# A change to a kernel

A Trainium2 kernel in raw Bass. Each change is traced through the code before it is run; then its result is given, and at the end why.

## The inputs

From the reference program:

~~~python
kernel_name = 'mk_conv_preact_d4_conv_nchw384_r2_411509'
~~~

The reference program's inputs, by name, type and shape:

~~~text
x: float32 [16, 192, 32, 32]
L0_conv_qkv_w: float32 [576, 192]
L0_conv_proj_w: float32 [192, 192]
L0_conv_proj_b: float32 [192]
L1_conv_x_proj_weight: float32 [4, 38, 192]
L1_conv_dt_projs_weight: float32 [4, 192, 6]
L1_conv_dt_projs_bias: float32 [4, 192]
L1_conv_A_logs: float32 [768, 16]
L1_conv_Ds: float32 [768]
L1_conv_ln_weight: float32 [192]
L1_conv_ln_bias: float32 [192]
L2_conv_weight: float32 [192, 1, 3, 3]
L2_conv_bias: float32 [192]
L3_conv_in_proj_w: float32 [844, 192]
L3_conv_conv_w: float32 [448, 1, 3, 3]
L3_conv_conv_b: float32 [448]
L3_conv_dt_bias: float32 [12]
L3_conv_A_log: float32 [12]
L3_conv_D: float32 [12]
L3_conv_norm_w: float32 [384]
L3_conv_norm_b: float32 [384]
L3_conv_out_proj_w: float32 [192, 384]
~~~

## The kernel

This version passes the check below. Parts that the changes do not touch are left out, as marked.

~~~python
from contextlib import ExitStack
import concourse.bass as bass
from concourse import mybir
F32 = mybir.dt.float32
BF16 = mybir.dt.bfloat16
ALU = mybir.AluOpType
ACT = mybir.ActivationFunctionType
AX = mybir.AxisListType
B, C, H, W = 16, 192, 32, 32
L = H * W
HALF = 512
CT = [128, C - 128]
HEADS, DH = 6, 32
K, N, R = 4, 16, 6
TOP = 30
NH, HP, NS = 12, 32, 32
DI = NH * HP
ZT = DI // 128
Q = 128
NCH = L // Q
RP = 2 * 2 * N
STACK = 2 * 32 + 2 * NH
XDW = 2 * (2 * N + R)
RING = 3
PAD = H + 2
SOFTPLUS_LINEAR = 30.0
REPLACED = -3.0e38
def consts():
    import numpy as np
    ch = np.arange(C)
    same = (ch[:, None] // 6 == ch[None, :] // 6).astype(np.float32) / 6
    group = np.zeros((128, 2, 256), np.float32)
# ... lines 33 to 39 stand in the diff
    sel_head = np.zeros((STACK, DI), np.float32)
    for part in range(3):
        for sign in range(2):
            rows = 32 * part + NH * sign + h
            stack[rows, h] = 1
            stack[rows, NH + sign] = 1
        sel_head[32 * part + h] = h[:, None] == np.arange(DI)[None, :] // HP
    i = np.arange(128)
    return {
        "ident": np.eye(128, dtype=np.float32),
        "group": group,
        "ones": np.ones((128, 128), np.float32),
        "sel_y_": sel_y,
        "upper": (i[:, None] <= i[None, :]).astype(np.float32),
        "head_blocks": stack,
        "sel_head": sel_head,
        "mask": np.where(i[:, None] <= i[None, :], 0, -1e30).astype(np.float32),
    }
def build(nc, x, out, wqk, wv, wp, pb, xpw, dtw, dtb, alog, ds, lnw, lnb, cw, cb, wz, wx, wdt,
          mcw, mcb, dtb3, alog3, d3, nw, nb, wo, ident, group, ones, sel_y_, upper, head_blocks,
          sel_head, mask, n_batch=B, phases=4):
    ctx = ExitStack()
    with ctx:
        def sb(name, shape, dt=F32):
            return ctx.enter_context(nc.sbuf_tensor(name, shape, dt))
        sems = []
        def sem(name):
            s = ctx.enter_context(nc.semaphore(name))
            sems.append(s)
            return s
        c_ident = sb("c_ident", [128, 128])
        c_identb = sb("c_identb", [128, 128], BF16)
# ... lines 72 to 78 stand in the diff
        c_mask = sb("c_mask", [128, 128], BF16)
        w_qk = sb("w_qk", [128, 2, 3 * 128])
        w_v = sb("w_v", [128, 2, C])
        w_p = sb("w_p", [128, 2, 256])
        v_pb = sb("v_pb", [128, 2])
        w_xp = sb("w_xp", [128, 2, 2, XDW])
        w_dt = sb("w_dt", [128, 2, 3, 128])
        v_dtb = sb("v_dtb", [128, 6])
        v_na = sb("v_na", [128, K * 24])
        v_ds = sb("v_ds", [128, 2, K])
        v_dsum = sb("v_dsum", [128, 2])
        v_lnw = sb("v_lnw", [128, 2])
        v_lnb = sb("v_lnb", [128, 2])
        v_cw = sb("v_cw", [128, 2, 9])
# ... lines 93 to 104 left out
        w_o = sb("w_o", [128, ZT, C])
# ... lines 106 to 116 left out
        def area(shape, dt=F32):
            n = 1
            for s in shape:
                n *= s
            words = n if dt == F32 else (n + 1) // 2
            v = arena[:, used[0]:used[0] + words]
            used[0] += words
            assert used[0] <= WORDS, used[0]
            if dt != F32:
                v = v.bitcast(dt)
            if len(shape) > 1:
                names = "abcd"[:len(shape)]
                v = v.rearrange(f"p ({' '.join(names)}) -> p {' '.join(names)}",
                                **{n_: s for n_, s in zip(names[1:], shape[1:])})
            return v
        ps = [ctx.enter_context(nc.psum_tensor(f"ps{i}", [128, L], F32)) for i in range(4)]
        dt_d = nc.dram_tensor("scan_dt", [n_batch, K, C, L], F32).ap()
        du_d = nc.dram_tensor("scan_dtu", [n_batch, K, C, L], F32).ap()
        bc_d = nc.dram_tensor("scan_bc", [n_batch, 2, 2 * 2 * N, L], F32).ap()
# ... lines 136 to 141 left out
        s_al = sem("decay_rates_loaded")
        s_at = sem("decay_rates_turned")
        s_na = sem("decay_rates_in_rows")
# ... lines 145 to 147 left out
        with nc.Block() as block:
            loads = []
            def two(dst, src):
                loads.append((dst[0:128, 0], src[0:128]))
                loads.append((dst[0:64, 1], src[128:192]))
            loads += [(c_ident[:], ident), (c_group[:], group), (c_ones[:], ones), (sel_y[:], sel_y_),
# ... lines 154 to 157 left out
            two(w_p[:, :, 0:C], wp)
            two(w_p[:, :, C:256], wp[:, 128:C])
            two(v_pb, pb)
            loads.append((v_pb[64:128, 1], pb[128:192]))
            for g in range(2):
                for i in range(2):
                    at = 2 * N * i
                    two(w_xp[:, :, g, at:at + N], xpw[:, 2 * g, 16 * i:16 * i + N])
                    two(w_xp[:, :, g, at + N:at + 2 * N], xpw[:, 2 * g + 1, 16 * i:16 * i + N])
                    at = 2 * 2 * N + R * i
                    two(w_xp[:, :, g, at:at + R], xpw[:, 2 * g + i, 96:96 + R])
                    loads.append((w_dt[at:at + R, g, i, :], dtw[:, g + 2 * i, 0:128]))
                    loads.append((w_dt[at:at + R, g, 2, 64 * i:64 * i + 64], dtw[:, g + 2 * i, 128:C]))
                    loads.append((v_dtb[:, 3 * g + i], dtb[g + 2 * i, 0:128]))
                    loads.append((v_dtb[64 * i:64 * i + 64, 3 * g + 2], dtb[g + 2 * i, 128:C]))
            for k in range(K):
                loads.append((v_ds[0:128, 0, k], ds[k, 0:128]))
                loads.append((v_ds[0:64, 1, k], ds[k, 128:C]))
# ... lines 176 to 180 left out
            two(w_x, wx)
            two(w_dt3, wdt)
            for t in range(4):
                n = min(128, DI + 2 * NS - 128 * t)
                loads.append((v_mcw[0:n, t], mcw[128 * t:128 * t + n]))
                loads.append((v_mcb[0:n, t], mcb[128 * t:128 * t + n]))
            loads.append((v_mcbC[:], mcb[DI + NS:DI + 2 * NS]))
            loads.append((v_dtb3[:], dtb3.partition_broadcast(128)))
            loads.append((v_na3[:], alog3.partition_broadcast(128)))
            for h in range(NH):
                loads.append((v_d3[HP * (h % 4):HP * (h % 4) + HP, h // 4:h // 4 + 1],
                              d3[h:h + 1].partition_broadcast(HP)))
            for t in range(ZT):
                loads.append((v_nw[:, t], nw[128 * t:128 * t + 128]))
# ... lines 195 to 202 stand in the diff
                        dst = dst.unsqueeze(len(dst.shape))
                    if len(src.shape) < len(dst.shape):
                        src = src.unsqueeze(len(src.shape))
                    queue.dma_start(dst, src).then_inc(done, 16)
# ... lines 207 to 218 stand in the diff
                load(pool, sw, s_ld2)
            @block.scalar
            def _(act):
                act.wait_ge(s_wz, 1)
# ... lines 223 to 237 stand in the diff
                nc.vector.tensor_copy(c_mask[:], mask_f[:, :]).then_inc(s_w, 1)
                nc.vector.tensor_copy(c_selhead[:], selhead_f[0:STACK, :]).then_inc(s_w, 1)
                nc.vector.tensor_scalar(c_mean[:], c_ones[:], 1.0 / C, None, ALU.mult).then_inc(s_w, 1)
                nc.vector.memset(v_eps5[:], 1e-5).then_inc(s_w, 1)
                nc.vector.memset(g_mv[:], 0.0).then_inc(s_w, 1)
                for tap in range(9):
                    nc.vector.tensor_scalar(diag[:, tap, :], c_ident[0:64, 0:64], v_mcw[0:64, 3, tap:tap + 1],
                                            None, ALU.mult).then_inc(s_w, 1)
                for c, m in enumerate(CT):
                    nc.vector.reduce_sum(v_dsum[0:m, c:c + 1], v_ds[0:m, c, :], AX.X).then_inc(s_ds, 1)
                dve.wait_ge(s_we, 2)
                nc.vector.tensor_scalar(v_na[:], v_na[:], -1.0, None, ALU.mult).then_inc(s_w, 1)
                nc.vector.tensor_scalar(v_na3[:], v_na3[:], -1.0, None, ALU.mult).then_inc(s_w, 1)
        g_stat = sem("group_stats_ready")
# ... lines 252 to 256 left out
        def norm_stats(h, x_in=X):
            for t, n in enumerate(CT):
                nc.vector.bn_stats(g_st[0:n, t, h, :], x_in[0:n, t, HALF * h:HALF * h + HALF]).then_inc(g_dve, 1)
        def norm_dve(dve, u, writes, x_in=X, begun=False, room=None, rows_of=CT):
# ... lines 261 to 263 left out
            for t, n in enumerate(CT):
# ... lines 265 to 267 left out
            nc.vector.tensor_tensor(g_mv[:, :, 2], g_mv[:, :, 0], g_mv[:, :, 0], ALU.mult).then_inc(g_stat, 1)
# ... lines 269 to 273 left out
            nc.vector.tensor_tensor(g_t[:, :, 3], g_t[:, :, 0], g_t[:, :, 0], ALU.mult).then_inc(g_dve, 1)
# ... lines 275 to 281 left out
            for m in range(2):
                for t, n in enumerate(rows_of):
# ... lines 284 to 286 left out
                    nc.vector.tensor_scalar(dst[:, rows, :], src[:, rows, :], g_t[0:n, t, 0:1], g_t[0:n, t, 2:3],
                                            ALU.subtract, ALU.mult).then_inc(g_xn, 1)
        def norm_pe(pe, u):
            pe.wait_ge(g_stat, u + 1)
            for t in range(2):
                for s, m in enumerate(CT):
# ... lines 293 to 345 left out
        def attn_sp(sp):
            where = {"QM": QM, "QL": QL, "KM": KM, "KL": KL, "HI": HI, "MI": MI, "LO": LO}
            for t in range(PAIRS):
                for part, ready in (("HI", a_qkc), ("MI", a_mi), ("LO", a_lo)):
                    for k in range(2):
                        for h in (2 * t, 2 * t + 1):
                            i, r = place(h, k)
                            sp.wait_ge(ready, i + 1)
                            for dst, at, src in PARTS[k]:
                                if src == part:
                                    sp.dma_start(where[dst][DH * at:DH * at + DH, h, :],
# ... lines 357 to 364 left out
        def attn_pe(pe):
            def project(i, P):
                for h in range(2):
                    pe.wait_ge(g_xn, 2 * (h + 1))
                    for c, m in enumerate(CT):
# ... lines 370 to 372 left out
            def values(j):
                if j % 4 == 0:
                    pe.wait_ge(a_rs, j // 4 + 1)
                for c, m in enumerate(CT):
                    mm = nc.tensor.matmul(ps[j // 4][:, 256 * (j % 4):256 * (j % 4) + C],
# ... lines 378 to 452 left out
            for c, kk in enumerate(CT):
                for m in range(2):
                    pe.wait_ge(a_o, 4 * (PAIRS - 1) + (2 * m + 2 if c == 1 else 0))
                    for o, n in enumerate((128, 128)):
# ... lines 457 to 460 left out
        def attn_act(act):
            def high(i):
                act.wait_ge(a_qk, i + 1)
                nc.scalar.activation(HI[:, i, :], ps[i][:], ACT.Copy).then_inc(a_qkc, 1)
            def middle(i):
                act.wait_ge(a_rs, i + 1)
                nc.scalar.activation(MI[:, i, :], RS[:, i, :], ACT.Copy).then_inc(a_mi, 1)
# ... lines 468 to 471 left out
            for g in range(2):
                act.wait_ge(a_v, g + 1)
                nc.scalar.activation(V[:, 4 * g:4 * g + 4, :, 0:DH],
                                     ps[g][:].rearrange("p (j c) -> p j c", j=4)[:, :, 0:C].rearrange(
                                         "p j (h d) -> p j h d", d=DH), ACT.Copy).then_inc(a_vc, 1)
            def guard(t):
                act.wait_ge(a_r, t + 1)
                for e in range(2):
                    nc.scalar.activation(QL[2 * DH:REST, 2 * t + e, :], ps[3][64 * e + 32:64 * e + 33, :], ACT.Copy,
                                         scale=-1.0).then_inc(a_rc, 1)
            guard(0)
            for t in range(PAIRS):
                for j in range(NCH):
                    if NCH * t + j >= 2:
                        act.wait_ge(a_pv, NCH * t + j - 1)
                    for e in range(2):
                        act.wait_ge(a_st, 2 * (NCH * t + j) + e + 1)
                        nc.scalar.activation(PT[:, 2 * (j % 2) + e, :], ps[e][:], ACT.Exp, scale=DH ** -0.5).then_inc(a_e, 1)
# ... lines 490 to 496 left out
                nc.scalar.activation(OC[:, :], ps[2][:], ACT.Copy).then_inc(a_oc, 1)
        def attn_dve(dve, b):
# ... lines 499 to 501 left out
            def maxima(t, both):
                for i in range(2 * NCH * t, 2 * NCH * (t + 1)):
# ... lines 504 to 508 left out
                    if t == 2:
# ... lines 510 to 514 left out
                        if k in (2, 4):
                            dve.wait_ge(a_rd, k)
                            scale(0, k // 2 - 1)
# ... lines 518 to 525 left out
            for m in range(2):
                for o, n in enumerate((128, 128)):
# ... lines 528 to 536 left out
        def scale(t, m):
            cols = slice(HALF * m, HALF * m + HALF)
            for e in range(2):
                h, r = 2 * t + e, 64 * e
                nc.vector.tensor_tensor(OA[DH * (h % 4):DH * (h % 4) + DH, h // 4, cols], OC[r:r + 32, cols],
                                        RD[r + 32:r + 64, cols], ALU.mult).then_inc(a_o, 1)
        def divide(dve, t):
            dve.wait_ge(a_oc, t + 1)
            for m in range(2):
                invert(slice(HALF * m, HALF * m + HALF))
                dve.wait_ge(a_rd, 4 + 2 * (t - 1) + m + 1)
                scale(t, m)
        used[0] = 0
        XT = area([2, L])
        XD = area([2, L])
        DT = area([6, L])
        DU = area([6, L])
        Bb = area([K, L])
        Cb = area([K, L])
        dtr = area([RING, L])
        dur = area([RING, L])
        bu = area([2, L])
        hs = area([2, L])
        YA = area([2, L])
        hc = [DT[:, 0, :], DT[:, 1, :], DT[:, 2, :], DU[:, 0, :], DU[:, 1, :], DU[:, 2, :]]
        RSTD = bu[:, 0, :]
        m_t = sem("scan_transposed_ready")
        m_xd = sem("scan_xdbl_psum_ready")
        m_xc = sem("scan_xdbl_copied")
        m_dtp = sem("scan_dt_psum_ready")
        m_cl = sem("scan_dt_clamped")
        m_e = sem("scan_dt_exp")
        m_ln = sem("scan_dt_log")
        m_dt = sem("scan_dt_ready")
# ... lines 571 to 576 stand in the diff
        m_dul = [sem(f"scan_dtu_block_loaded_{i}") for i in range(RING)]
        m_bp = sem("scan_b_block_in_psum")
        m_da = sem("scan_decay")
        m_buv = sem("scan_input_by_vector")
        m_bup = sem("scan_input_by_pool")
        m_h = sem("scan_state")
        m_hc = sem("scan_product")
        m_y = sem("scan_products_summed")
        m_ev = sem("scan_group_taken")
        m_mu = sem("scan_mean_ready")
        m_ce = sem("scan_centred")
        m_sq = sem("scan_squares_ready")
        m_va = sem("scan_var_ready")
        m_sd = sem("scan_std_ready")
        m_rs = sem("scan_rstd_ready")
        m_n = sem("scan_normalised")
# ... lines 593 to 613 stand in the diff
            else:
                eng.wait_ge(m_buv, inputs_by_vector(i))
        DT_PS = (2, 3, 0, 1, 2, 3)
        def source(u):
            s, v = u // 3, u % 3
            return (XN, XT)[s][:, 0 if v < 2 else 1, :]
        def scan_pe(pe):
            for s in range(2):
                if s == 1:
                    pe.wait_ge(m_t, 2)
                for h in range(2):
                    if s == 0:
                        pe.wait_ge(g_xn, 4 + 2 * (h + 1))
                    for c, m in enumerate(CT):
# ... lines 628 to 631 left out
            for u in range(6):
                s, v = u // 3, u % 3
                pe.wait_ge(m_xc, (1, 1, 1, 2, 2, 2)[u])
                if u >= 4:
                    pe.wait_ge(m_dt, u - 3)
                for h in range(2):
                    mm = nc.tensor.matmul(ps[DT_PS[u]][:, HALF * h:HALF * h + HALF], w_dt[RP:XDW, s, v, :],
                                          XD[RP:XDW, s, HALF * h:HALF * h + HALF], start=True, stop=True)
                mm.then_inc(m_dtp, 1)
            pe.wait_ge(m_dt, 6)
            for n in range(NSTEP // BATCH):
                pe.wait_ge(m_hc, BATCH * (n + 1))
                g = STEPS[BATCH * n][0]
                if g > 0 and BATCH * n == GROUP_END[g - 1] + 1:
                    pe.wait_ge(m_ev, g)
                seen = {st[3] for st in STEPS[GROUP_END[g - 1] + 1 if g else 0:BATCH * n]}
# ... lines 648 to 654 stand in the diff
                        fresh.add(q)
                mm.then_inc(m_y, 1)
            for src, ready, each, done, P in ((YA, m_ev, 0, m_mu, ps[0]), (hs, m_sq, 2, m_va, ps[1])):
                for h in range(2):
                    pe.wait_ge(ready, 4 if src is YA else 2 + each * h)
                    for c, m in enumerate(CT):
                        mm = nc.tensor.matmul(P[:, HALF * h:HALF * h + HALF], c_mean[0:m, :],
# ... lines 662 to 670 stand in the diff
                    if v < 2:
                        sp.dma_start(dt_d[b, s + 2 * v, 0:128, :], DT[:, u, :]).then_inc(m_w[s], 16)
                    else:
                        for i in range(2):
                            sp.dma_start(dt_d[b, s + 2 * i, 128:C, :], DT[64 * i:64 * i + 64, u, :]).then_inc(m_w[s], 16)
                    if u % 2 == 0:
                        sp.wait_ge(m_dup, u // 2 + 1)
                    else:
                        sp.wait_ge(m_dud, u // 2 + 1)
                    if v < 2:
                        sp.dma_start(du_d[b, s + 2 * v, 0:128, :], DU[:, u, :]).then_inc(m_w[s], 16)
# ... lines 682 to 706 stand in the diff
                nc.scalar.activation(XT[:, c, :].rearrange("p (w h) -> p w h", h=H),
                                     XN[:, c, :].rearrange("p (h w) -> p w h", w=W), ACT.Copy).then_inc(m_t, 1)
            for s in range(2):
                act.wait_ge(m_xd, s + 1)
                nc.scalar.activation(XD[0:XDW, s, :], ps[s][0:XDW, :], ACT.Copy).then_inc(m_xc, 1)
            for u in range(6):
                act.wait_ge(m_cl, u + 1)
                nc.scalar.activation(DT[:, u, :], DT[:, u, :], ACT.Exp).then_inc(m_e, 1)
                act.wait_ge(m_e, u + 1)
# ... lines 716 to 733 stand in the diff
                    act.wait_ge(m_ce, 2 * h + c + 1)
                    nc.scalar.activation(hs[0:m, c, halves[h]], YA[0:m, c, halves[h]], ACT.Square).then_inc(m_sq, 1)
            for h in range(2):
                act.wait_ge(m_va, h + 1)
                nc.scalar.activation(RSTD[:, halves[h]], ps[1][:, halves[h]], ACT.Ln, bias=v_eps5[:]).then_inc(m_sd, 1)
            for h in range(2):
                act.wait_ge(m_sd, h + 1)
                nc.scalar.activation(RSTD[:, halves[h]], RSTD[:, halves[h]], ACT.Exp, scale=-0.5).then_inc(m_rs, 1)
            for h in range(2):
                for c, m in enumerate(CT):
                    act.wait_ge(m_n, 2 * h + c + 1)
                    nc.scalar.activation(YA[0:m, c, halves[h]], YA[0:m, c, halves[h]], ACT.Gelu, bias=v_lnb[0:m, c:c + 1],
                                         scale=v_lnw[0:m, c:c + 1]).then_inc(m_ge, 1)
        def scan_dve(dve):
# ... lines 748 to 755 left out
            def times_u(u):
                dve.wait_ge(m_dt, u + 1)
                nc.vector.tensor_tensor(DU[:, u, :], DT[:, u, :], source(u), ALU.mult).then_inc(m_dud, 1)
# ... lines 759 to 769 left out
            softplus(4)
            softplus(5)
            times_u(5)
            def taken(g):
                last = GROUP_END[g] // BATCH + 1
                dve.wait_ge(m_y, last)
                c = g % 2
                n = CT[c]
                if g < 2:
                    nc.vector.scalar_tensor_tensor(YA[0:n, c, :], XN[0:n, c, :], v_dsum[0:n, c:c + 1], ps[3][0:n, :],
                                                   ALU.mult, ALU.add).then_inc(m_ev, 1)
                else:
                    dve.wait_ge(m_ev, g - 1)
                    y = YA[0:n, c, :].rearrange("p (h w) -> p h w", w=W)
# ... lines 784 to 796 stand in the diff
                    dve.wait_ge(m_hc, i - 1)
                o = slice(None, None, -1) if k >= 2 else slice(None)
                nc.vector.tensor_tensor_scan(hs[:, i % 2, o], ps[2][:, o], bu[:, i % 2, o], 0.0, ALU.mult,
                                             ALU.add).then_inc(m_h, 1)
                for g_ in range(3):
                    if i == GROUP_END[g_] + 3:
                        taken(g_)
            taken(3)
            halves = [slice(HALF * h, HALF * h + HALF) for h in range(2)]
            for h in range(2):
                dve.wait_ge(m_mu, h + 1)
                for c, m in enumerate(CT):
                    nc.vector.tensor_tensor(YA[0:m, c, halves[h]], YA[0:m, c, halves[h]], ps[0][0:m, halves[h]],
                                            ALU.subtract).then_inc(m_ce, 1)
            for h in range(2):
                dve.wait_ge(m_rs, h + 1)
                for c, m in enumerate(CT):
                    dve.wait_ge(m_sq, 2 * h + c + 1)
                    nc.vector.tensor_tensor(YA[0:m, c, halves[h]], YA[0:m, c, halves[h]], RSTD[0:m, halves[h]],
                                            ALU.mult).then_inc(m_n, 1)
            for h in range(2):
                for c, m in enumerate(CT):
                    dve.wait_ge(m_ge, 2 * h + c + 1)
                    nc.vector.tensor_tensor(X[0:m, c, halves[h]], X[0:m, c, halves[h]], YA[0:m, c, halves[h]],
                                            ALU.add).then_inc(m_x, 1)
                if h == 0:
                    dve.wait_ge(m_x, 2)
                    norm_stats(0)
        def scan_pool(pool):
            for u in (0, 2, 4):
                pool.wait_ge(m_dt, u + 1)
                if u >= 3:
# ... lines 829 to 849 stand in the diff
        S = [area([2, L]) for _ in range(2)]
        M8 = area([2, 5, 8])
        XPv = XP.rearrange("p t (h w) -> p t h w", w=PAD)
        k_z = sem("conv_border_cleared")
        k_cd = sem("conv_taps_ready")
        k_s = sem("conv_psum_ready")
        k_sc = sem("conv_scores_ready")
        k_m = sem("topk_steps")
        k_x = sem("conv_added")
        def conv_pe(pe):
            pe.wait_ge(g_xn, 12)
            pe.wait_ge(k_z, 1)
            pe.wait_ge(k_cd, 9)
            for h in range(2):
# ... lines 864 to 872 left out
        def conv_pool(pool):
            pool.wait_ge(m_y, NSTEP // BATCH)
            pool.wait_ge(m_ev, 4)
            pool.memset(XP[:, :, :], 0.0).then_inc(k_z, 1)
            for tap in range(9):
                pool.tensor_scalar(CD[:, tap, :], c_ident[:], v_cw[:, 0, tap:tap + 1], 1.0,
                                   ALU.mult, ALU.mult).then_inc(k_cd, 1)
        def conv_dve(dve):
# ... lines 881 to 888 left out
            step(nc.vector.tensor_scalar(acc, XPv[0:64, 1, 0:H, 0:W], v_cw[0:64, 1, 0:1], v_cb[0:64, 1:2],
                                         ALU.mult, ALU.add))
            for tap in range(1, 9):
                step(nc.vector.scalar_tensor_tensor(acc, XPv[0:64, 1, tap // 3:tap // 3 + H, tap % 3:tap % 3 + W],
                                                    v_cw[0:64, 1, tap:tap + 1], acc, ALU.mult, ALU.add))
            for t, n in ((1, CT[1]), (0, CT[0])):
# ... lines 895 to 903 left out
                step(nc.vector.scalar_tensor_tensor(
                    S[1][0:n, t, :].rearrange("p (h w) -> p h w", w=W), S[0][0:n, t, :].rearrange("p (h w) -> p h w", w=W),
                    REPLACED, XPv[0:n, t, 1:1 + H, 1:1 + W], ALU.is_equal, ALU.mult))
# ... lines 907 to 1000 left out
        def mix_pe(pe):
            def project(s):
# ... lines 1003 to 1007 left out
                for h in range(2):
                    pe.wait_ge(g_xn, 12 + 2 * (h + 1))
                    for c, m in enumerate(CT):
# ... lines 1011 to 1013 left out
            for s in range(5):
                project(s)
                if s == 2:
                    for j in range(NCH):
                        for c, m in enumerate(CT):
# ... lines 1019 to 1048 left out
            def exponents(c):
# ... lines 1050 to 1054 left out
                for g in range(3):
# ... lines 1056 to 1058 left out
                    mm = nc.tensor.matmul(P, c_identb[:], c_mask[:].unsqueeze(1).to_broadcast([128, 4, Q]),
# ... lines 1060 to 1069 left out
            def out_proj(h):
                if h == 0:
                    pe.wait_ge(b_exc, NCH)
                for t in range(ZT):
                    pe.wait_ge(b_gz, ZT * h + t + 1)
                    for o, n in enumerate(CT):
# ... lines 1076 to 1085 left out
            for c in range(NCH):
# ... lines 1087 to 1116 left out
                if c < NCH // 2:
                    if c >= 1:
                        pe.wait_ge(b_zhc, c)
                    for k, m in enumerate(CT):
# ... lines 1121 to 1132 left out
        def mix_act(act):
            act.wait_ge(b_z, 2)
            def projected(s):
# ... lines 1136 to 1138 left out
                if i < 4:
                    nc.scalar.activation(CPv[0:n, i, 1:1 + H, 1:1 + W], ps[p][0:n, :].rearrange(
                        "p (h w) -> p h w", w=W), ACT.Copy).then_inc(b_zc, 1)
                else:
                    nc.scalar.activation(Z[:, i - 4, :], ps[p][:], ACT.Copy).then_inc(b_zc, 1)
# ... lines 1144 to 1146 left out
            nc.scalar.activation(e_t[:, :], e_t[:, :], ACT.Exp).then_inc(b_d3, 1)
# ... lines 1148 to 1151 left out
            nc.scalar.activation(csp[0:STACK, :], ps[2][0:STACK, :], ACT.Copy).then_inc(b_hi, 1)
            act.wait_ge(b_res, 1)
            nc.scalar.activation(csp[32:64, :], csres[32:64, :], ACT.Copy).then_inc(b_mid, 1)
            nc.scalar.activation(csmid[64:STACK, :], csres[64:STACK, :], ACT.Copy).then_inc(b_mid, 1)
# ... lines 1156 to 1165 left out
            nc.scalar.activation(dte[:, :], dte[:, :], ACT.Exp).then_inc(b_dec, 1)
            nc.scalar.activation(dec[:, :], dec[:, :], ACT.Exp).then_inc(b_dec, 1)
            def decays(c):
# ... lines 1169 to 1171 left out
                nc.scalar.activation(EX[:, c % 2, 0:L], ps[0][:], ACT.Exp)
                nc.scalar.activation(EX[:, c % 2, L:L + HALF], ps[1][:, 0:HALF], ACT.Exp).then_inc(b_exc, 1)
# ... lines 1174 to 1178 left out
            def scale(h):
# ... lines 1180 to 1182 left out
                nc.scalar.activation(rs[:, :], ps[1][:, HALF:L], ACT.Ln, bias=v_eps5[:], scale=C / DI).then_inc(b_sd, 1)
                act.wait_ge(b_sd, 2 * h + 1)
                nc.scalar.activation(rs[:, :], rs[:, :], ACT.Exp, scale=-0.5).then_inc(b_sd, 1)
            decays(0)
            for c in range(NCH):
# ... lines 1188 to 1190 left out
                nc.scalar.activation(ECS[:, c % 2, :], ps[3][:, HALF:HALF + DI], ACT.Exp).then_inc(b_ec, 1)
                if c + 1 < NCH:
                    decays(c + 1)
                if 1 <= c <= NCH // 2:
                    act.wait_ge(b_zh, c)
                    nc.scalar.activation(Z[:, 1 + (c - 1) // 2, half((c - 1) % 2)], ps[1][:, HALF:L],
                                         ACT.Copy).then_inc(b_zhc, 1)
                if c == NCH // 2 + 1:
                    squares(0)
                if c == NCH // 2 + 2:
                    scale(0)
            squares(1)
            scale(1)
        def blocks(eng, c, done):
            eng.tensor_tensor(csb[0:STACK, c % 2, :].rearrange("p (h q) -> p h q", q=Q),
                              csi[0:STACK, tokens(c)].unsqueeze(1).to_broadcast([STACK, NH, Q]),
                              c_heads[:, 0:NH].unsqueeze(2).to_broadcast([STACK, NH, Q]), ALU.mult).then_inc(done, 1)
        def image_rows(t, lo, hi, tap):
            return CPv[:, t, lo + tap // 3:hi + tap // 3, tap % 3:tap % 3 + W]
        def convolve(t, taps, lo=0):
            dve = nc.vector
            acc = XC[:, t, :].rearrange("p (h w) -> p h w", w=W)[:, lo:H, :]
            for tap in taps:
                src, w = image_rows(t, lo, H, tap), v_mcw[:, t, tap:tap + 1]
                if tap == 0:
                    dve.tensor_scalar(acc, src, w, None, ALU.mult).then_inc(b_tap, 1)
                else:
                    dve.wait_ge(b_tap, 8 * t + tap)
                    dve.scalar_tensor_tensor(acc, src, w, acc, ALU.mult, ALU.add).then_inc(
                        b_xv if tap == 8 else b_tap, 1)
        def convolve_pool(pool):
            acc = XC[:, 2, :].rearrange("p (h w) -> p h w", w=W)[:, 0:POOL_ROWS, :]
            for tap in range(9):
# ... lines 1224 to 1226 left out
                pool.tensor_scalar(dst, image_rows(2, 0, POOL_ROWS, tap), v_mcw[:, 2, tap:tap + 1], 1.0,
                                   ALU.mult, ALU.mult).then_inc(b_xm, 1)
# ... lines 1229 to 1233 left out
        def mix_dve(dve):
            def heads(v):
                return v.unsqueeze(2).to_broadcast([v.shape[0], NH, HP])
# ... lines 1237 to 1239 left out
            bias = v_dtb3[:].unsqueeze(1).to_broadcast([128, NCH, NH])
# ... lines 1241 to 1250 left out
            na = v_na3[:].unsqueeze(1).to_broadcast([128, NCH, NH])
            da3 = dAT.rearrange("p (c h) -> p c h", h=NH)
            nc.vector.tensor_tensor(da3, dtT[:, :, :], na, ALU.mult).then_inc(b_da, 1)
            dve.wait_ge(b_da, 1)
            dve.wait_ge(b_z, 3)
            for sign in range(2):
                for p in range(3):
                    at = 32 * p + NH * sign
                    nc.vector.tensor_scalar(dAR[:, :, at:at + NH], da3, 1.0 - 2.0 * sign, None,
                                            ALU.mult).then_inc(b_da, 1)
# ... lines 1261 to 1272 left out
            for dst, own, ones_ in ((csi, NH, NH + 1), (csl, NH + 1, NH)):
                nc.vector.tensor_scalar(dst[0:STACK, :], csp[0:STACK, :], c_heads[:, own:own + 1],
                                        c_heads[:, ones_:ones_ + 1], ALU.mult, ALU.add).then_inc(b_st, 1)
# ... lines 1276 to 1279 left out
            def scaled_x(c):
# ... lines 1281 to 1284 left out
                nc.vector.tensor_tensor(XDT[:, c % 2, :].rearrange("p (h q) -> p h q", q=HP),
                                        ps[3][:, 0:DI].rearrange("p (h q) -> p h q", q=HP), heads(dtT[:, c, :]),
                                        ALU.mult).then_inc(b_xdt, 1)
            def attention(c):
# ... lines 1289 to 1291 left out
                nc.vector.tensor_tensor(att, att, ps[3][:, DI:DI + Q].unsqueeze(1).to_broadcast([128, NH, Q]),
                                        ALU.mult).then_inc(b_att, 1)
            def centre(h):
                y = Y[:, :, half(h)]
                dve.wait_ge(b_mu, h + 1)
                nc.vector.scalar_tensor_tensor(y, ps[1][:, HALF:L].unsqueeze(1).to_broadcast([128, ZT, HALF]),
                                               -C / DI, y, ALU.mult, ALU.add).then_inc(b_ce, 1)
            def finish(h):
                dve.wait_ge(b_sd, 2 * h + 2)
                dve.wait_ge(b_sq, h + 1)
                for t in range(ZT + 1):
                    if t < ZT:
                        y = Y[:, t, half(h)]
                        nc.vector.scalar_tensor_tensor(y, y, v_nw[:, t:t + 1], rs[:, :], ALU.mult,
                                                       ALU.mult).then_inc(b_n, 1)
                    if t >= 1:
                        y = Y[:, t - 1, half(h)]
                        dve.wait_ge(b_n, ZT * h + t)
                        nc.vector.scalar_tensor_tensor(y, y, v_nb[:, t - 1:t], Z[:, t - 1, half(h)], ALU.add,
                                                       ALU.mult).then_inc(b_gz, 1)
            def added(h):
                for o, n in enumerate(CT):
# ... lines 1314 to 1318 left out
            for c in range(NCH):
                if c >= 1:
                    dve.wait_ge(b_pr, c)
                nc.vector.tensor_tensor(st_t[0:32, :].rearrange("p (h q) -> p h q", q=HP),
                                        prev[0:32, c % 2, :].rearrange("p (h q) -> p h q", q=HP),
                                        heads(dec[0:32, NH * c:NH * c + NH]), ALU.mult).then_inc(b_pd, 1)
                dve.wait_ge(b_ec, c + 1)
                nc.vector.tensor_tensor(t1[:, :], ps[2][:, 0:DI], ECS[:, c % 2, :], ALU.mult).then_inc(b_y1, 1)
# ... lines 1327 to 1340 left out
                for t in range(ZT):
                    y = Y[:, t, tokens(c)]
                    ins = nc.vector.scalar_tensor_tensor(y, XC[:, t, tokens(c)], v_d3[:, t:t + 1], y, ALU.mult, ALU.add)
# ... lines 1344 to 1354 left out
        def mix_pool(pool):
# ... lines 1356 to 1363 left out
            for c in range(NCH):
# ... lines 1365 to 1371 left out
                pool.tensor_tensor(XW[:, c % 2, :].rearrange("p (h q) -> p h q", q=HP),
                                   XDT[:, c % 2, :].rearrange("p (h q) -> p h q", q=HP),
                                   dte[:, NH * c:NH * c + NH].unsqueeze(2).to_broadcast([128, NH, HP]),
                                   ALU.mult).then_inc(b_xw, 1)
        done, dones = [(a_x, 4), (m_x, 4), (k_x, 2), (b_x, 4)][phases - 1]
        with nc.Block() as block:
            @block.sync
            def _(sp):
                for c, m in enumerate(CT):
                    sp.dma_start(XI[0:m, c, :], x[0, 128 * c:128 * c + m, :]).then_inc(s_x, 16)
                sp.dma_start(XI[64:128, 1, :], x[0, 128:C, :]).then_inc(s_x, 16)
                sp.sem_inc(s_out, 1)
        with nc.Fori(0, n_batch) as b:
            with nc.Block() as block:
                @block.sync
                def _(sp):
                    attn_sp(sp)
                    sp.wait_ge(a_x, 4)
                    for c, m in enumerate(CT):
                        sp.dma_start(XI[0:m, c, :], x[b + 1, 128 * c:128 * c + m, :]).then_inc(s_x, 16)
                    sp.dma_start(XI[64:128, 1, :], x[b + 1, 128:C, :]).then_inc(s_x, 16)
# ... lines 1393 to 1395 left out
                    for c, m in enumerate(CT):
                        sp.dma_start(out[b, 128 * c:128 * c + m, :], X[0:m, c, :]).then_inc(s_out, 16)
                @block.tensor
                def _(pe):
# ... lines 1400 to 1412 left out
                def _(act):
# ... lines 1414 to 1425 left out
                def _(dve):
# ... lines 1427 to 1442 left out
                def _(pool):
# ... lines 1444 to 1451 left out
            for i, s in enumerate(sems):
                engines[i % len(engines)].sem_clear(s)
            nc.all_engine_barrier()
        with nc.Block() as block:
            @block.sync
            def _(sp):
                sp.wait_ge(s_x, 48 * (n_batch + 1))
                sp.wait_ge(s_out, 32 * n_batch + 1)
def layout(inp):
    import numpy as np
    f = {k: np.ascontiguousarray(v) for k, v in inp.items()}
    wqkv = f["L0_conv_qkv_w"].T
    def stacks(xp):
        o = np.zeros((C, K, 102), xp.dtype)
        for s in range(K):
            g, j = s // 2, s % 2
            for part in range(3):
                for i in range(2):
                    at = 32 * part + 16 * i
                    o[:, s, at:at + N] = xp[:, g + 2 * i, R + N * j:R + N * j + N]
# ... lines 1472 to 1475 left out
    d = {
        "x": np.concatenate([f["x"], f["x"][:1]]).reshape(B + 1, C, L),
        "wqk": np.concatenate([wqkv[:, :128], wqkv[:, C:C + 128], wqkv[:, 128:C], wqkv[:, C + 128:2 * C]], 1), "wv": wqkv[:, 2 * C:],
# ... lines 1479 to 1481 left out
        "dtb": f["L1_conv_dt_projs_bias"], "alog": f["L1_conv_A_logs"].reshape(K, C, N),
        "ds": f["L1_conv_Ds"].reshape(K, C), "lnw": f["L1_conv_ln_weight"], "lnb": f["L1_conv_ln_bias"],
        "cw": f["L2_conv_weight"].reshape(C, 9), "cb": f["L2_conv_bias"],
# ... lines 1485 to 1489 left out
    return {k: np.ascontiguousarray(v) for k, v in d.items()}
def kernel(**inputs):
    import numpy as np
# ... lines 1493 to 1499 left out
    args["out"] = nc.dram_tensor("out_x", (B, C, L), F32, kind="ExternalOutput").ap()
    build(nc, **args)
    r = run_bass_kernel_spmd(nc, [arrays], core_ids=[0])
    return r.results[0]["out_x"].reshape(B, C, H, W)
~~~

## The check

Each version is built for the chip and then run in the instruction-level simulator with its race detector on. The run must end, and the outputs must be finite and agree with the reference within bounds. A version can fail by a data race, a semaphore race, a deadlock, NaN or inf, wrong values, a read of memory that it has not written, or a refusal by the build. The simulator fills memory that was never written with NaN and refuses most reads of bytes that still belong to an earlier tile.

## Change 1, to the kernel above

~~~diff
--- before.py
+++ after.py
@@ -33,7 +33,7 @@
     group[:, 0, :C] = same[:128]
     group[:64, 1, :C] = same[128:]
     group[:, :, C:] = group[:, :, 128:C]
-    sel_y = (np.arange(128)[:, None, None] % 8 + 8 * np.arange(4)[None, :, None]
+    sel_y = (np.arange(128)[:, None, None] // 8 + 16 * np.arange(2)[None, :, None]
              == np.arange(32)[None, None, :]).astype(np.float32)
     h = np.arange(NH)
     stack = np.zeros((STACK, NH + 2), np.float32)
@@ -72,7 +72,7 @@
         c_group = sb("c_group", [128, 2, 256])
         c_ones = sb("c_ones", [128, 128])
         c_mean = sb("c_mean", [128, 128])
-        sel_y = sb("sel_y", [128, 4, 32])
+        sel_y = sb("sel_y", [128, 2, 32])
         c_upper = sb("c_upper", [128, 128])
         c_heads = sb("c_heads", [STACK, NH + 2])
         c_selhead = sb("c_selhead", [STACK, DI], BF16)
@@ -195,8 +195,8 @@
                 loads.append((v_nb[:, t], nb[128 * t:128 * t + 128]))
                 loads.append((w_o[:, t], wo[128 * t:128 * t + 128]))
             hw, hw2, sw = loads[0::3], loads[1::3], loads[2::3]
-            alog_f = area([K, C // 8, N])
-            alog_t = area([N, K * C // 8])
+            alog_f = area([K, C // 16, N])
+            alog_t = area([8, 2 * K * C // 16])
             def load(queue, part, done):
                 for dst, src in part:
                     if len(dst.shape) < len(src.shape):
@@ -207,12 +207,12 @@
             @block.sync
             def _(sp):
                 for k in range(K):
-                    sp.dma_start(alog_f[0:8, k], alog[k].rearrange("(j d) n -> d j n", d=8)).then_inc(s_al, 16)
+                    sp.dma_start(alog_f[0:16, k], alog[k].rearrange("(j d) n -> d j n", d=16)).then_inc(s_al, 16)
                 sp.wait_ge(s_wz, 1)
                 load(sp, hw, s_ld)
-                sp.wait_ge(s_at, 1)
-                for n in range(N):
-                    sp.dma_start(v_na[8 * n:8 * n + 8, :], alog_t[0:8, n, :]).then_inc(s_na, 16)
+                sp.wait_ge(s_at, 2)
+                for d in range(16):
+                    sp.dma_start(v_na[8 * d:8 * d + 8, :], alog_t[d:d + 1, :, :]).then_inc(s_na, 16)
             @block.gpsimd
             def _(pool):
                 pool.wait_ge(s_wz, 1)
@@ -223,15 +223,17 @@
                 load(act, hw2, s_ld)
                 act.wait_ge(s_ld, 16 * (len(hw) + len(hw2)))
                 act.wait_ge(s_ld2, 16 * len(sw))
-                act.wait_ge(s_na, 16 * N)
+                act.wait_ge(s_na, 16 * 16)
                 nc.scalar.activation(v_na[:], v_na[:], ACT.Exp).then_inc(s_we, 1)
                 nc.scalar.activation(v_na3[:], v_na3[:], ACT.Exp).then_inc(s_we, 1)
             @block.vector
             def _(dve):
                 nc.vector.memset(w_dt[RP:XDW, :, :, :], 0.0).then_inc(s_wz, 1)
                 dve.wait_ge(s_al, 16 * K)
-                nc.vector.tensor_copy(alog_t[0:8].rearrange("d n m -> d m n"),
-                                      alog_f[0:8].rearrange("d k j n -> d (k j) n")).then_inc(s_at, 1)
+                for f in range(2):
+                    nc.vector.tensor_copy(alog_t[0:16].rearrange("d n (m f) -> d m f n", f=2)[:, :, f, :],
+                                          alog_f[0:16].rearrange("d k j (f n) -> d (k j) f n", f=2)[:, :, f, :]).then_inc(
+                                              s_at, 1)
                 dve.wait_ge(s_ld, 16 * (len(hw) + len(hw2)))
                 dve.wait_ge(s_ld2, 16 * len(sw))
                 nc.vector.tensor_copy(c_identb[:], c_ident[:]).then_inc(s_w, 1)
@@ -571,6 +573,7 @@
         m_dup = sem("scan_dtu_ready_by_pool")
         m_dud = sem("scan_dtu_ready_by_vector")
         m_w = [sem(f"scan_rows_in_dram_{s}") for s in range(2)]
+        m_bw = [sem(f"scan_b_and_c_in_dram_{s}") for s in range(2)]
         m_bl = [sem(f"scan_b_block_loaded_{k}") for k in range(K)]
         m_cl_ = [sem(f"scan_c_block_loaded_{k}") for k in range(K)]
         m_dtl = [sem(f"scan_dt_block_loaded_{i}") for i in range(RING)]
@@ -593,21 +596,29 @@
         m_ge = sem("scan_gelu_ready")
         m_x = sem("scan_added")
         STEPS = []
+        RUNS = []
         for g, (s, c) in enumerate(((0, 0), (0, 1), (1, 0), (1, 1))):
-            for r in range(4):
-                for k in (s, s + 2):
+            for k in (s, s + 2):
+                RUNS.append((len(STEPS), k))
+                for r in range(2):
                     for q in range(4 if c == 0 else 2):
-                        STEPS.append((g, k, 16 * c + 4 * q + r, q, r))
+                        for f in range(2):
+                            STEPS.append((g, k, 8 * c + 2 * q + r, q, r, f))
         NSTEP = len(STEPS)
         GROUP_END = [max(i for i, st in enumerate(STEPS) if st[0] == g) for g in range(4)]
         BATCH = 4
         NHC = len(hc)
         def on_pool(i):
-            return i % 3 == 2
+            return i % 3 == 0
         def inputs_by_pool(i):
             return sum(on_pool(j) for j in range(i + 1))
         def inputs_by_vector(i):
             return i + 1 - inputs_by_pool(i)
+        def wait_inputs(eng, i):
+            if inputs_by_pool(i):
+                eng.wait_ge(m_bup, inputs_by_pool(i))
+            if inputs_by_vector(i):
+                eng.wait_ge(m_buv, inputs_by_vector(i))
         def wait_input(eng, i):
             if on_pool(i):
                 eng.wait_ge(m_bup, inputs_by_pool(i))
@@ -648,7 +659,7 @@
                 for h in range(2):
                     fresh = set(seen)
                     for i in range(BATCH * n, BATCH * n + BATCH):
-                        _, _, _, q, r = STEPS[i]
+                        _, _, _, q, r, _ = STEPS[i]
                         mm = nc.tensor.matmul(ps[3][32 * q:32 * q + 32, HALF * h:HALF * h + HALF], sel_y[:, r, :],
                                               hc[i % NHC][:, HALF * h:HALF * h + HALF], start=q not in fresh,
                                               stop=not any(st[0] == g and st[3] == q for st in STEPS[i + 1:]))
@@ -662,9 +673,24 @@
                                               src[0:m, c, HALF * h:HALF * h + HALF], start=(c == 0), stop=(c == 1))
                     mm.then_inc(done, 1)
         def scan_sp(sp, b):
+            def blocks_of(s, k):
+                if s == 1:
+                    last = RUNS[2 + k // 2 + 1][0] - 1
+                    wait_inputs(sp, last)
+                    sp.wait_ge(m_bp, 2 * (3 + k // 2))
+                for f in range(2):
+                    at = 2 * N * (k // 2) + 8 * f
+                    sp.dma_start(Bb[:, 2 * (k // 2) + f, :], bc_d[b, s, at:at + 8, :].unsqueeze(0).to_broadcast(
+                        [16, 8, L])).then_inc(m_bl[k], 16)
+                if s == 1:
+                    sp.wait_ge(m_hc, last + 1)
+                for f in range(2):
+                    at = 2 * N * (k // 2) + N + 8 * f
+                    sp.dma_start(Cb[:, 2 * (k // 2) + f, :], bc_d[b, s, at:at + 8, :].unsqueeze(0).to_broadcast(
+                        [16, 8, L])).then_inc(m_cl_[k], 16)
             for s in range(2):
                 sp.wait_ge(m_xc, s + 1)
-                sp.dma_start(bc_d[b, s, :, :], XD[0:RP, s, :]).then_inc(m_w[s], 16)
+                sp.dma_start(bc_d[b, s, :, :], XD[0:RP, s, :]).then_inc(m_bw[s], 16)
                 for v in range(3):
                     u = 3 * s + v
                     sp.wait_ge(m_dt, u + 1)
@@ -682,25 +708,29 @@
                     else:
                         for i in range(2):
                             sp.dma_start(du_d[b, s + 2 * i, 128:C, :], DU[64 * i:64 * i + 64, u, :]).then_inc(m_w[s], 16)
-            for i in range(NSTEP):
-                g, k, j, _, _ = STEPS[i]
-                s = g // 2
+                    if u == 0:
+                        sp.wait_ge(m_bw[0], 16)
+                        blocks_of(0, 0)
+                    if u == 1:
+                        blocks_of(0, 2)
+            for i in range(0, NSTEP, 2):
+                g, k, j, _, _, _ = STEPS[i]
+                s, m = g // 2, i // 2
+                if i == GROUP_END[1] + 1 - 8 + 2:
+                    sp.wait_ge(m_bw[1], 16)
+                    blocks_of(1, 1)
+                if i == GROUP_END[1] + 1 + 2:
+                    blocks_of(1, 3)
                 if i in (0, GROUP_END[1] + 1):
-                    sp.wait_ge(m_w[s], 9 * 16)
-                    for d in (s, s + 2):
-                        at = 2 * N * (d // 2)
-                        sp.dma_start(Bb[:, d, :], bc_d[b, s, at:at + N, :].unsqueeze(1).to_broadcast(
-                            [N, 8, L])).then_inc(m_bl[d], 16)
-                        sp.dma_start(Cb[:, d, :], bc_d[b, s, at + N:at + 2 * N, :].unsqueeze(1).to_broadcast(
-                            [N, 8, L])).then_inc(m_cl_[d], 16)
-                if i >= RING:
-                    sp.wait_ge(m_da, i - RING + 1)
-                sp.dma_start(dtr[:, i % RING, :], dt_d[b, k, 8 * j:8 * j + 8, :].unsqueeze(0).to_broadcast(
-                    [N, 8, L])).then_inc(m_dtl[i % RING], 16)
-                if i >= RING:
-                    wait_input(sp, i - RING)
-                sp.dma_start(dur[:, i % RING, :], du_d[b, k, 8 * j:8 * j + 8, :].unsqueeze(0).to_broadcast(
-                    [N, 8, L])).then_inc(m_dul[i % RING], 16)
+                    sp.wait_ge(m_w[s], 8 * 16)
+                if m >= RING:
+                    sp.wait_ge(m_da, i - 2 * RING + 2)
+                sp.dma_start(dtr[:, m % RING, :], dt_d[b, k, 16 * j:16 * j + 16, :].unsqueeze(1).to_broadcast(
+                    [16, 8, L])).then_inc(m_dtl[m % RING], 16)
+                if m >= RING:
+                    wait_inputs(sp, i - 2 * RING + 1)
+                sp.dma_start(dur[:, m % RING, :], du_d[b, k, 16 * j:16 * j + 16, :].unsqueeze(1).to_broadcast(
+                    [16, 8, L])).then_inc(m_dul[m % RING], 16)
         def scan_act(act):
             for c in range(2):
                 act.wait_ge(g_xn, 7 + c)
@@ -716,18 +746,19 @@
                 nc.scalar.activation(DT[:, u, :], DT[:, u, :], ACT.Ln, bias=1.0).then_inc(m_ln, 1)
             act.wait_ge(m_dt, 6)
             for i in range(NSTEP):
-                g, k, j, _, _ = STEPS[i]
-                if i in (0, GROUP_END[1] + 1):
-                    if i:
-                        act.wait_ge(m_buv, inputs_by_vector(i - 1))
-                    for e, d in enumerate((g // 2, g // 2 + 2)):
-                        act.wait_ge(m_bl[d], 16)
-                        nc.scalar.activation(ps[e][:], Bb[:, d, :], ACT.Copy).then_inc(m_bp, 1)
-                act.wait_ge(m_dtl[i % RING], 16 * (i // RING + 1))
+                g, k, j, _, _, f = STEPS[i]
+                if i in [r[0] for r in RUNS]:
+                    act.wait_ge(m_bl[k], 32)
+                    for e in range(2):
+                        if i:
+                            wait_inputs(act, i - 2 + e)
+                        nc.scalar.activation(ps[e][:], Bb[:, 2 * (k // 2) + e, :], ACT.Copy).then_inc(m_bp, 1)
+                act.wait_ge(m_dtl[i // 2 % RING], 16 * (i // 2 // RING + 1))
                 if i:
                     act.wait_ge(m_h, i)
-                nc.scalar.activation(ps[2][:], dtr[:, i % RING, :], ACT.Exp,
-                                     scale=v_na[:, 24 * k + j:24 * k + j + 1]).then_inc(m_da, 1)
+                at = 24 * k + 2 * j + f
+                nc.scalar.activation(ps[2][:], dtr[:, i // 2 % RING, :], ACT.Exp,
+                                     scale=v_na[:, at:at + 1]).then_inc(m_da, 1)
             halves = [slice(HALF * h, HALF * h + HALF) for h in range(2)]
             for h in range(2):
                 for c, m in enumerate(CT):
@@ -784,13 +815,13 @@
                     nc.vector.tensor_tensor(y, y, ps[3][0:n, :].rearrange("p (w h) -> p h w", h=H),
                                             ALU.add).then_inc(m_ev, 1)
             for i in range(NSTEP):
-                g, k, j, _, _ = STEPS[i]
+                g, k, j, _, _, f = STEPS[i]
                 if i >= 2:
                     dve.wait_ge(m_h, i - 1)
                 if not on_pool(i):
-                    dve.wait_ge(m_dul[i % RING], 16 * (i // RING + 1))
-                    dve.wait_ge(m_bp, 2 * (g // 2) + k // 2 + 1)
-                    nc.vector.tensor_tensor(bu[:, i % 2, :], dur[:, i % RING, :], ps[k // 2][:], ALU.mult).then_inc(m_buv, 1)
+                    dve.wait_ge(m_dul[i // 2 % RING], 16 * (i // 2 // RING + 1))
+                    dve.wait_ge(m_bp, 2 * (2 * g + k // 2) + f + 1)
+                    nc.vector.tensor_tensor(bu[:, i % 2, :], dur[:, i // 2 % RING, :], ps[f][:], ALU.mult).then_inc(m_buv, 1)
                 wait_input(dve, i)
                 dve.wait_ge(m_da, i + 1)
                 if i >= 2:
@@ -829,21 +860,23 @@
                     pool.wait_ge(m_t, 2)
                 pool.tensor_tensor(DU[:, u, :], DT[:, u, :], source(u), ALU.mult).then_inc(m_dup, 1)
             def state_input(i):
-                _, k, _, _, _ = STEPS[i]
-                pool.wait_ge(m_dul[i % RING], 16 * (i // RING + 1))
-                pool.wait_ge(m_bl[k], 16)
+                _, k, _, _, _, f = STEPS[i]
+                pool.wait_ge(m_dul[i // 2 % RING], 16 * (i // 2 // RING + 1))
+                pool.wait_ge(m_bl[k], 32)
                 if i >= 2:
                     pool.wait_ge(m_h, i - 1)
-                pool.tensor_tensor(bu[:, i % 2, :], dur[:, i % RING, :], Bb[:, k, :], ALU.mult).then_inc(m_bup, 1)
+                pool.tensor_tensor(bu[:, i % 2, :], dur[:, i // 2 % RING, :], Bb[:, 2 * (k // 2) + f, :], ALU.mult).then_inc(m_bup, 1)
             for i in range(NSTEP):
-                _, k, _, _, _ = STEPS[i]
+                _, k, _, _, _, f = STEPS[i]
+                if i == 0:
+                    state_input(0)
                 if i + 1 < NSTEP and on_pool(i + 1):
                     state_input(i + 1)
-                pool.wait_ge(m_cl_[k], 16)
+                pool.wait_ge(m_cl_[k], 32)
                 pool.wait_ge(m_h, i + 1)
                 if i >= NHC:
                     pool.wait_ge(m_y, (i - NHC) // BATCH + 1)
-                pool.tensor_tensor(hc[i % NHC], hs[:, i % 2, :], Cb[:, k, :], ALU.mult).then_inc(m_hc, 1)
+                pool.tensor_tensor(hc[i % NHC], hs[:, i % 2, :], Cb[:, 2 * (k // 2) + f, :], ALU.mult).then_inc(m_hc, 1)
         used[0] = 0
         XP = area([2, PAD * PAD])
         CD = area([9, 128])
~~~

### Trace

1. Hunks in order.
- `sel_y` becomes `[128, 2, 32]`, selecting on `p // 8 + 16 * r`; its tile shrinks to match.
- `alog_f` is `[K, 12, 16]` on 16 partitions; `alog_t` is `[8, 96]` per partition; 16 DMAs fill `v_na`; `s_at` target is 2 and `s_na` target is 256.
- `m_bw` (two semaphores) is added.
- `STEPS` gains `f`, `RUNS` is new, `on_pool` becomes `i % 3 == 0`, and `wait_inputs` is new.
- PE unpacks six fields.
- SP: `blocks_of`, early B/C loads, `m_w` target 8*16, and one dtr/dur load per two steps.
- Act: copies B into `ps[0]`/`ps[1]` per run.
- DVE and Pool: index by `f`, slot `i // 2 % RING`, and `m_bl`/`m_cl_` targets of 32.

2. Layout. Partition p = 8d + n', with d 0..15 and n' 0..7. dtr and dur use `.unsqueeze(1).to_broadcast([16, 8, L])`, so row d is repeated over 8 partitions. Bb and Cb use `.unsqueeze(0)`, so state 8f+n' is repeated over 16 groups. `sel_y` sums p//8 = d into column d+16r. With j = 8c+2q+r, channel 16j+d is 128c+32q+16r+d, which is PSUM row 32q+16r+d. The largest j is 8+2+1 = 11, giving rows 176..191 of 192. These agree.

3. Are the decay rates in the same order? The destination view `d n (m f) -> d m f n` at f is [16,48,8]; the source `(k j) f n` at f is [16,48,8]. Entry (d,n,2m+f) with m = 12k+j gives column 24k+2j+f, which is Act's `at = 24 * k + 2 * j + f`. Then `alog_t[d:d+1, :, :]` (1x8x96, one partition) goes to `v_na[8d:8d+8, :]` (8x96): 768 elements each, in the same order. Source dim 0 has count 1 and later dims stay inside that partition, as the Trainium skill's SBUF page requires; the destination steps partitions in dim 0. The ranks differ, but `Bb[:, d, :]` (rank 2) already took a rank-3 source. Two copies increment `s_at`, and SP waits for 2. Sixteen DMAs give 256. Both scratch areas are half their old size.

4. Steps. Groups have 32, 16, 32, 16 steps; ends are 31, 47, 79, 95; NSTEP is 96. `RUNS` starts are 0(k0), 16(k2), 32(k0), 40(k2), 48(k1), 64(k3), 80(k1), 88(k3). PE batch 0 holds q0,q0,q1,q1: `fresh.add(q)` makes only the first of each q start. Batch 2 (r=1) finds q0 and q1 in `seen`, so it accumulates. All ends fall on multiples of 4. Field `st[3]` is still q.

5. Input counts. Pool takes 0, 3, 6, ...; vector takes the rest. `inputs_by_vector(0)` is 0, guarded in `wait_inputs`. Pool issues `state_input(0)` at i=0, then input i+1 ahead of product i. Input 3 is issued at i=2 after `m_h` >= 2, so scan 1, the last reader of `bu[:, 1]`, is done. Vector step 2 waits `m_h` >= 1 before rewriting slot 0. No cycle: input i+1 needs scan i-1 only.

6. `ps[0]`/`ps[1]` reuse. At run start 16 Act waits inputs through 14 before `ps[0]` and through 15 before `ps[1]`; the last f=0 and f=1 readers are 14 and 15. DVE waits `2 * (2 * g + k // 2) + f + 1`; run index 2g+k//2 is 1 at step 16, so 3 then 4. Each ps tensor is two whole banks, so Act on one while DVE reads the other does not meet in a bank. Does Act waiting for input 15 block itself? Input 15 needs scan 13 only, whose decay is already issued. Run 0 is covered by `act.wait_ge(m_dt, 6)`.

7. Ring. At SP i=6, m=3, slot 0: `m_da` >= 2 (steps 0,1), and inputs through 1. At i=48, m=24: `m_da` >= 44 and inputs through 43, the pair m=21. At i=94, m=47, slot 2: `m_da` >= 90. Readers wait 16*(m//3+1). The previous load on a slot has been awaited before its reuse, so no two DMAs share a partial count.

8. Semaphores of DMAs. Each `m_bl[k]` gets two DMAs and every wait asks for the whole 32; `m_cl_` likewise. `m_w[s]` now has four dt and four du DMAs, total 128, as awaited. `bc_d` has `m_bw[s]` >= 16 before any read.

9. Early loads: Bb/Cb are written after u=0, where formerly all rows had to be in DRAM. Could attention still use those arena bytes? SP has passed `sp.wait_ge(a_x, 4)`, the attention result, and then `m_xc`, `m_dt` and `m_dup`. Lines 748-755 and 759-769 of softplus are left out; nothing printed uses Bb there.

10. A removed link: `m_cl_` used to imply that `m_w` was full, which protected `hc`, lying over DT and DU 0..2. Can Pool overwrite them while SP's stores still read? Product 0 waits `m_h` >= 1; scan 0 waits `m_da`; Act waits `m_dtl`; that DMA is issued only after `sp.wait_ge(m_w[s], 8 * 16)` at i=0. All six stored slabs belong to s=0, so the chain holds.

11. Second direction. At SP i=42 `blocks_of(1, 1)`: last = `RUNS[3][0]` - 1 = 39. It waits inputs through 39, `m_bp` >= 6 (runs 0..2), and `m_hc` >= 40 for Cb. Steps 40..47 use indices 2 and 3 only. Pairs through 41 are already issued, so step 39 can finish. At i=50 `blocks_of(1, 3)`: last = 47, `m_bp` >= 8, `m_hc` >= 48. Pool issues `state_input(48)` before product 47; that needs pair 24, issued at i=48, and `m_bl[1]`, loaded at i=42. Product 47 also needs `m_y` >= 11, that is steps through 43, whose products precede it, and `m_ev` >= 1 from `taken(0)` at step 34. No cycle. Act at 64 waits `m_bl[3]`, loaded at 50.

12. Tail: the last Pool input is 93, the last vector input 95; `taken(3)` follows, then `ps[0]` is reused by PE after `m_ev` >= 4. `m_bw` enters `sems` and is cleared with the rest.

13. Nothing found fails. The riskiest access is Pool's `hc` write over DT/DU after the weakened `m_cl_`, closed by `sp.wait_ge(m_w[s], 8 * 16)` before the first `dtr` load. A residual doubt is the rank-3 source into `v_na`. The forecast is a pass.

Verdict before the run: it passes the check (chance of passing: 88 in 100).

### Result

The version passed the check.

## Why change 1 passed

A near version failed with a data race:

~~~text
RaceCondition: Single-core race (core 0)
READ(scan_bc) without proper synchronization with prior op WRITE(scan_bc) that updates scan_rows_in_dram_0 to 16, but this READ only waited on scan_rows_in_dram_0 >= 0. Both are SDMA packets (numbered per (queue, engine) ring, over the whole run, in the order their producers registered them): prior is packets on HWDGE queue of SP (qSPDynamicHW) engines 0,1,2,3,4,5,6,7,8,9,10,11,12,13,14,15 (#136 on engine 0); current is packets on HWDGE queue of SP (qSPDynamicHW) engines 0,1,2,3,4,5,6,7,8,9,10,11,12,13,14,15 (#154 on engine 0): the two DMAs spray these bytes over their engines differently (or  [cut]
[cut]
~~~

From that version to this one:

~~~diff
--- before.py
+++ after.py
@@ -574,4 +574,5 @@
         m_dud = sem("scan_dtu_ready_by_vector")
         m_w = [sem(f"scan_rows_in_dram_{s}") for s in range(2)]
+        m_bw = [sem(f"scan_b_and_c_in_dram_{s}") for s in range(2)]
         m_bl = [sem(f"scan_b_block_loaded_{k}") for k in range(K)]
         m_cl_ = [sem(f"scan_c_block_loaded_{k}") for k in range(K)]
@@ -690,5 +691,5 @@
             for s in range(2):
                 sp.wait_ge(m_xc, s + 1)
-                sp.dma_start(bc_d[b, s, :, :], XD[0:RP, s, :]).then_inc(m_w[s], 16)
+                sp.dma_start(bc_d[b, s, :, :], XD[0:RP, s, :]).then_inc(m_bw[s], 16)
                 for v in range(3):
                     u = 3 * s + v
@@ -708,18 +709,19 @@
                         for i in range(2):
                             sp.dma_start(du_d[b, s + 2 * i, 128:C, :], DU[64 * i:64 * i + 64, u, :]).then_inc(m_w[s], 16)
+                    if u == 0:
+                        sp.wait_ge(m_bw[0], 16)
+                        blocks_of(0, 0)
+                    if u == 1:
+                        blocks_of(0, 2)
             for i in range(0, NSTEP, 2):
                 g, k, j, _, _, _ = STEPS[i]
                 s, m = g // 2, i // 2
-                if i == 0:
-                    blocks_of(s, s)
-                    blocks_of(s, s + 2)
-                if i == GROUP_END[1] + 1 - 16:
-                    sp.wait_ge(m_w[1], 9 * 16)
                 if i == GROUP_END[1] + 1 - 8 + 2:
+                    sp.wait_ge(m_bw[1], 16)
                     blocks_of(1, 1)
                 if i == GROUP_END[1] + 1 + 2:
                     blocks_of(1, 3)
-                if i == 0:
-                    sp.wait_ge(m_w[0], 9 * 16)
+                if i in (0, GROUP_END[1] + 1):
+                    sp.wait_ge(m_w[s], 8 * 16)
                 if m >= RING:
                     sp.wait_ge(m_da, i - 2 * RING + 2)
~~~

The easiest place to break was the early B/C load: `blocks_of` reads `bc_d` that SP itself stored a few DMAs before. In the near version that store counted on `m_w[0]`, and `blocks_of(s, s)` ran at `i == 0` ahead of `sp.wait_ge(m_w[0], 9 * 16)`. The message says so: the WRITE of `scan_bc` updates `scan_rows_in_dram_0` to 16, and the READ waited only for >= 0. The read is likely the first Bb load of `blocks_of(0, 0)`; the message names the buffer, not the line.

The rule comes from the message and the Trainium skill's DMA page: one queue does not order a DMA that reads what an earlier DMA wrote; the full completion count does. Here `sp.wait_ge(m_bw[0], 16)` stands before `blocks_of(0, 0)`, and `sp.wait_ge(m_bw[1], 16)` before `blocks_of(1, 1)`. Each `m_bw[s]` has one producer, so 16 means the whole store. Waiting for 16 on `m_w[0]` at `u == 0` would not have meant that, since dt and du stores count there too (not run).

The later rows keep their own wait: `m_w[s]` has four dt and four du stores, so `8 * 16` before the first pair of each direction. In the original kernel `sp.wait_ge(m_w[s], 9 * 16)` stood before the B/C loads.

On a chip. No chip run of this version is shown, and a pass in the simulator leaves that open.

The trace in hindsight. The forecast was right, and step 8 decided it: "`bc_d` has `m_bw[s]` >= 16 before any read" is what the near version lacked.

False words:
- Step 4, "All ends fall on multiples of 4": the ends are 31, 47, 79, 95; the group starts 0, 32, 48, 80 are multiples.
- Step 5, "input i+1 needs scan i-1 only", and step 6, "Input 15 needs scan 13 only": Pool also waits `m_dul` and `m_bl`, and product 13 ahead of it waits `m_y` >= 2. No cycle follows.
- Step 6, "the last f=0 and f=1 readers are 14 and 15": 15 % 3 is 0, so Pool takes input 15 and reads `Bb`; the last reader of `ps[1]` in run 0 is step 13 on the vector engine. Waiting through 15 covers it all the same.

Step 9 partly rests on left-out softplus lines. Step 13's risk, `hc` over DT and DU, is real and closed as written, but the near run shows the `bc_d` read was the riskier one. The pass settles step 13's doubt about the `v_na` source for build and simulator.

To carry over. When a DRAM read is moved ahead of a wait that covered several stores, check that it still waits for the full count of its own store, at a count that other DMAs in flight cannot fill; sharing the SP queue does not order a store and a later read of the same bytes.
